# A change to a kernel

A Trainium2 kernel in raw Bass. Each change is traced through the code before it is run; then its result is given, and at the end why.

## The inputs

The reference program's inputs, by name, type and shape:

~~~text
L0_attn_x: float32 [4, 512, 128]
L0_attn_W_in: float32 [128, 512]
L0_attn_conv_w: float32 [256, 1, 4]
L0_attn_conv_b: float32 [256]
L0_attn_W_x: float32 [256, 32]
L0_attn_W_dt: float32 [256, 256]
L0_attn_b_dt: float32 [256]
L0_attn_A_log: float32 [16]
L0_attn_D: float32 [256]
L0_attn_W_out: float32 [256, 128]
L0_ffn_w_fc: float32 [512, 128]
L0_ffn_b_fc: float32 [512]
L0_ffn_w_proj: float32 [128, 512]
L0_ffn_b_proj: float32 [128]
~~~

## The kernel

This version passes the check below.

~~~python
import concourse.bass as bass
from concourse import mybir
from contextlib import ExitStack
def mamba_gated_ffn_kernel(
    nc: bass.Bass,
    x: bass.AP,
    W_in: bass.AP,
    conv_w: bass.AP,
    conv_b: bass.AP,
    W_x: bass.AP,
    W_dt: bass.AP,
    b_dt: bass.AP,
    A_log: bass.AP,
    D: bass.AP,
    W_out: bass.AP,
    w_fc: bass.AP,
    b_fc: bass.AP,
    w_proj: bass.AP,
    b_proj: bass.AP,
    out: bass.AP,
):
    f32 = mybir.dt.float32
    i32 = mybir.dt.int32
    bf16 = mybir.dt.bfloat16
    ALU = mybir.AluOpType
    ACT = mybir.ActivationFunctionType
    AXX = mybir.AxisListType.X
    P = 128
    B, S, DM = x.shape
    DI = W_dt.shape[0]
    NH = DI // P
    NS = A_log.shape[0]
    TAPS = conv_w.shape[2]
    PAD = TAPS - 1
    HID = w_fc.shape[0]
    KC = HID // P
    TB = S // P
    NB = B * TB
    QB = 32
    M_BITS = 3
    MAGIC = 1.5 * 2.0 ** (23 - M_BITS)
    EXP_MASK = 0x7F800000
    SIGN_OFF = 0x7FFFFFFF
    TINY = 2.0 ** -126
    EPS = 1e-5
    SPLIT = 3
    R = 2 * NS
    x_v = x.rearrange("b (k p) m -> b p k m", p=P)
    out_v = out.rearrange("b (k p) m -> b p k m", p=P)
    ctx = ExitStack()
    with ctx:
        def sb(name, shape, dt=f32):
            return ctx.enter_context(nc.sbuf_tensor(name, shape, dt))
        def sem(name):
            return ctx.enter_context(nc.semaphore(name))
        win = sb("win", [P, 2 * DI])
        wk = sb("wk", [P, TAPS, DI])
        taps = sb("taps", [P, NH, TAPS])
        cb = sb("cb", [P, NH])
        wx3 = sb("wx3", [P, NH, SPLIT, R])
        wdt = sb("wdt", [P, NH, DI])
        bdt = sb("bdt", [P, NH])
        alog = sb("alog", [P, NS])
        aexp = sb("aexp", [P, NS])
        aneg = sb("aneg", [P, NS])
        dskip = sb("dskip", [P, NH])
        diagd = sb("diagd", [P, NH, P])
        wout = sb("wout", [P, NH, DM])
        wfc = sb("wfc", [P, KC, DM])
        wpj = sb("wpj", [P, HID])
        wam = sb("wam", [P, 2 * HID // QB])
        wmg = sb("wmg", [P, 2 * HID // QB])
        wq = sb("wq", [P, 2, HID], bf16)
        wqT = sb("wqT", [P, 2, HID], bf16)
        bias = sb("bias", [SPLIT, HID + DM])
        bhi = sb("bhi", [SPLIT, 2, HID + DM], bf16)
        bres = sb("bres", [SPLIT, 2, HID + DM])
        later = sb("later", [SPLIT, 2])
        bsp = sb("bsp", [SPLIT, HID + DM], bf16)
        ones3 = sb("ones3", [SPLIT, P], bf16)
        ident = sb("ident", [P, P])
        identb = sb("identb", [P, P], bf16)
        sel = sb("sel", [SPLIT * R, R, P], bf16)
        xt = sb("xt", [P, NB, DM])
        xn = sb("xn", [P, NB, DM])
        stat = sb("stat", [P, NB, 6])
        mv = sb("mv", [P, NB, 2])
        std = sb("std", [P, NB])
        rstd = sb("rstd", [P, NB])
        eps = sb("eps", [P, 2])
        xam = sb("xam", [P, NB * DM // QB])
        xmg = sb("xmg", [P, NB * DM // QB])
        xqs = sb("xqs", [P, 2, NB, DM], bf16)
        xq, xqT = xqs[:, 0, :, :], xqs[:, 1, :, :]
        xnT = sb("xnT", [P, B * (PAD + S)])
        xnTb = xnT[:, :].rearrange("p (b s) -> p b s", b=B)
        xc = sb("xc", [P, NH, B, S])
        sz = sb("sz", [P, NH, B, S])
        dts = sb("dts", [P, NH, B, S])
        spv = sb("spv", [P, NH, B, S])
        dtu = spv
        bct = sb("bct", [2 * R, S])
        parts = sb("parts", [SPLIT * R, B, S], bf16)
        hf = sb("hf", [P, 2, TB, HID])
        ham = sb("ham", [P, 2, TB * HID // QB])
        hmg = sb("hmg", [P, 2, TB * HID // QB])
        hq = sb("hq", [P, 2, TB, HID], bf16)
        hqT = sb("hqT", [P, TB, KC, P], bf16)
        g = xn
        cw = hq[:, 0, :, :].rearrange("p a c -> p (a c)").bitcast(f32)
        wtmp = hqT[:, :, :, :].rearrange("p a c t -> p (a c t)").bitcast(f32)
        RB, RH, RC = 4, 2, 4
        bsb = sb("bsb", [P, RB, S])
        dbu = sb("dbu", [P, RB, NH * S])
        hb = xnT[:, 0:RH * NH * S].rearrange("p (r s) -> p r s", r=RH)
        hc = hf[:, :, :, :].rearrange("p a t m -> p (a t m)").rearrange("p (r s) -> p r s", r=RC)
        xin = dbu[:, :, :].rearrange("p r s -> p (r s)")[:, 0:(B - 1) * NH * (PAD + S)].rearrange(
            "p (b h s) -> p b h s", b=B - 1, h=NH)
        yg = sb("yg", [P, NH, S])
        ps = ctx.enter_context(nc.psum_tensor("ps", [P, 8, S], f32))
        ld_x = [sem(f"ld_x{b}") for b in range(B)]
        ld_in = sem("ld_in")
        ld_w = sem("ld_w")
        s_id = sem("s_id")
        s_ident = sem("s_ident")
        s_sel = sem("s_sel")
        s_wk = sem("s_wk")
        s_wm = sem("s_wm")
        s_hm = sem("s_hm")
        s_dtu = sem("s_dtu")
        s_dbu = sem("s_dbu")
        s_v = sem("s_v")
        s_var = sem("s_var")
        s_xn = sem("s_xn")
        s_xmg = sem("s_xmg")
        s_xq = sem("s_xq")
        s_wmg = sem("s_wmg")
        s_wq = sem("s_wq")
        s_bsp = sem("s_bsp")
        s_aneg = sem("s_aneg")
        s_diag = sem("s_diag")
        s_pad = sem("s_pad")
        s_conv = sem("s_conv")
        s_parts = sem("s_parts")
        s_abs = sem("s_abs")
        s_dt = sem("s_dt")
        s_hmg = sem("s_hmg")
        s_hq = sem("s_hq")
        s_scan = sem("s_scan")
        s_hc = sem("s_hc")
        s_yfree = sem("s_yfree")
        s_og = sem("s_og")
        s_res = sem("s_res")
        s_std = sem("s_std")
        s_tev = sem("s_tev")
        s_u = sem("s_u")
        s_mev = sem("s_mev")
        s_vev = sem("s_vev")
        s_hi = sem("s_hi")
        s_gev = sem("s_gev")
        s_g = sem("s_g")
        s_aexp = sem("s_aexp")
        s_spe = sem("s_spe")
        s_ln = sem("s_ln")
        s_bsb = sem("s_bsb")
        s_da = sem("s_da")
        s_tps = sem("s_tps")
        s_mps = sem("s_mps")
        s_vps = sem("s_vps")
        s_bcps = sem("s_bcps")
        s_gps = sem("s_gps")
        s_bps = sem("s_bps")
        s_cps = sem("s_cps")
        s_sum = sem("s_sum")
        s_ops = sem("s_ops")
        s_out = sem("s_out")
        T_BANK, M_BANK, BC_BANK, V_BANK, G_BANK = (0, 1), (2, 3, 4), (5, 1, 5, 4), (6, 7), 0
        DA_BANK, BB_BANK, CB_BANK, Y_BANK, O_BANK = 0, 3, (4, 5), 6, 2
        CREDIT_SCAN, CREDIT_B, CREDIT_SUM = NH * RB, RB, NH * RC
        CREDIT_DA = CREDIT_SCAN - NH + 1
        LEAD, LEAD_COPY = 5, 2
        GATE_AT, PROJ_AT, FINAL_AT = 1, 3, 9
        SKIP_AT = 9
        SILU_AT, STEPS_AT = 15, 13
        BACK_AT = 1
        BACK_LAG = 4
        T_W, T_XQ = B, B + 2
        M_STEPS = ["in0", "in1", "in2", "in3", "fc0", "fc1", "fc2", "fc3"]
        V_STEPS = ["dt0", "dt1", "dt2", "hq0", "dt3", "hq1", "hq2", "hq3"]
        BACK = 2
        BACK_STEPS = [(b, j) for b in range(BACK, B) for j in range(NH + 1)]
        M_SLOTS, V_SLOTS = 2 * NH, NH
        assert M_SLOTS == TB and V_SLOTS == TB * KC // 8
        def in_part(b, i):
            return (i + NH) % M_SLOTS if b == 0 else i
        def m_slot(step, j):
            return M_SLOTS * M_STEPS.index(step) + j
        def v_slot(step, j):
            return V_SLOTS * V_STEPS.index(step) + j
        def conv_done(b, k, j):
            return ((b - 1) * TAPS + k) * NH + j + 1
        def back_step(n):
            k, off = divmod(n - BACK_AT, 2)
            return BACK_STEPS[k] if off == 0 and 0 <= k < len(BACK_STEPS) else None
        def tbank(i):
            return ps[:, T_BANK[i % 2], :]
        def mbank(i):
            return ps[:, M_BANK[i % 3], :]
        def vbank(i):
            return ps[:, V_BANK[i % 2], :]
        def flat(ap):
            return ap.rearrange("p a c -> p (a c)")
        def blocks(ap):
            return ap.rearrange("p (a c) -> p a c", c=QB)
        def spread(ap):
            return ap.unsqueeze(2).broadcast_to([ap.shape[0], ap.shape[1], QB])
        block = ctx.enter_context(nc.Block())
        IN_LOADS = [
            (win[:, :], W_in),
            (cw, conv_w.rearrange("d o k -> o (d k)").broadcast_to([P, DI * TAPS])),
            (cb[:, :], conv_b.rearrange("(h p) -> p h", p=P)),
            (taps[:, :, :], conv_w.rearrange("(h p) o k -> p h (o k)", p=P)),
        ]
        W_LOADS = [
            (wfc[:, :, :], w_fc.rearrange("(c p) k -> p c k", p=P)),
            (wpj[:, :], w_proj),
            (bias[:, 0:HID], b_fc.unsqueeze(0).broadcast_to([SPLIT, HID])),
            (bias[:, HID:HID + DM], b_proj.unsqueeze(0).broadcast_to([SPLIT, DM])),
            (wdt[:, :, :], W_dt.rearrange("(h p) n -> p h n", p=P)),
            (bdt[:, :], b_dt.rearrange("(h p) -> p h", p=P)),
            (alog[:, :], A_log.unsqueeze(0).broadcast_to([P, NS])),
            (dskip[:, :], D.rearrange("(h p) -> p h", p=P)),
            (wout[:, :, :], W_out.rearrange("(h p) n -> p h n", p=P)),
        ] + [(wx3[:, :, k, :], W_x.rearrange("(h p) n -> p h n", p=P)) for k in range(SPLIT)]
        IN_LOADED, LOADED = 16 * len(IN_LOADS), 16 * len(W_LOADS)
        @block.sync
        def _(sp):
            with nc.allow_non_contiguous_dma(reason="per-channel vectors, one element per partition"):
                sp.dma_start(xt[:, 0:TB, :], x_v[0]).then_inc(ld_x[0], 16)
                for dst, src in IN_LOADS:
                    sp.dma_start(dst, src).then_inc(ld_in, 16)
                for b in range(1, B):
                    sp.dma_start(xt[:, b * TB:(b + 1) * TB, :], x_v[b]).then_inc(ld_x[b], 16)
                for dst, src in W_LOADS:
                    sp.dma_start(dst, src).then_inc(ld_w, 16)
            for b in range(B):
                sp.wait_ge(s_res, b + 1)
                sp.dma_start(out_v[b], xt[:, b * TB:(b + 1) * TB, :]).then_inc(s_out, 16)
            sp.wait_ge(s_out, 16 * B)
        @block.gpsimd
        def _(pool):
            pool.memset(ident[:, :], 0.0).then_inc(s_id, 1)
            pool.memset(ones3[:, :], 1.0).then_inc(s_id, 1)
            pool.wait_ge(s_id, 1)
            pool.affine_select(out=ident[:, :], in_=ident[:, :], compare_op=ALU.not_equal, fill=1.0, base=0,
                               pattern=[[-1, P]], channel_multiplier=1).then_inc(s_ident, 1)
            pool.wait_ge(s_ident, 1)
            pool.tensor_copy(identb[:, :], ident[:, :]).then_inc(s_ident, 1)
            pool.wait_ge(ld_in, IN_LOADED)
            pool.tensor_tensor(wk[:, :, :], win[:, 0:DI].unsqueeze(1).broadcast_to([P, TAPS, DI]),
                               cw.rearrange("p (d k) -> p k d", k=TAPS), ALU.mult).then_inc(s_wk, 1)
            pool.wait_ge(s_wmg, 1)
            pool.tensor_tensor(blocks(wtmp[:, 0:HID]), blocks(flat(wfc[:, :, :])), spread(wmg[:, 0:HID // QB]),
                               ALU.add).then_inc(s_wm, 1)
            pool.tensor_tensor(blocks(wtmp[:, HID:2 * HID]), blocks(wpj[:, :]), spread(wmg[:, HID // QB:]),
                               ALU.add).then_inc(s_wm, 1)
            pool.memset(sel[:, :, :], 0.0).then_inc(s_id, 1)
            pool.wait_ge(s_id, 3)
            for k in range(SPLIT):
                pool.affine_select(out=sel[:, :, :], in_=sel[:, :, :], compare_op=ALU.not_equal, fill=1.0,
                                   base=-R * k, pattern=[[-1, R], [0, P]], channel_multiplier=1).then_inc(s_sel, 1)
                pool.wait_ge(s_sel, k + 1)
            for b in range(B):
                pool.wait_ge(s_hmg, b + 1)
                pool.tensor_tensor(blocks(flat(hf[:, b % 2, :, :])), blocks(flat(hf[:, b % 2, :, :])), spread(hmg[:, b % 2, :]),
                                   ALU.add).then_inc(s_hm, 1)
                if b == 0:
                    pool.wait_ge(s_wk, 1)
                if b >= 2:
                    pool.wait_ge(s_vps, v_slot(f"hq{b - 2}", V_SLOTS - 1) + 1)
                pool.wait_ge(s_hm, b + 1)
                pool.tensor_tensor(blocks(flat(hq[:, b % 2, :, :])), blocks(flat(hf[:, b % 2, :, :])),
                                   spread(hmg[:, b % 2, :]), ALU.subtract).then_inc(s_hq, 1)
            def dbu_unit(b, n, unit, ready):
                pool.wait_ge(s_dtu, ready)
                pool.wait_ge(s_bsb, unit)
                pool.tensor_tensor(dbu[:, n % RB, :].rearrange("p (h s) -> p h s", h=NH), dtu[:, :, b, :],
                                   bsb[:, n % RB, :].unsqueeze(1).broadcast_to([P, NH, S]),
                                   ALU.mult).then_inc(s_dbu, 1)
            for n in range(NS):
                dbu_unit(0, n, n + 1, 1)
            with pool.Fori(1, B) as b:
                for n in range(NS):
                    dbu_unit(b, n, pool.snap(pool.to_reg(b * NS + (n + 1))), B)
        @block.scalar
        def _(act):
            act.wait_ge(s_pad, 2)
            act.activation(eps[:, 1:2], eps[:, 0:1], ACT.Sqrt).then_inc(s_std, 1)
            def deviation(b):
                act.wait_ge(s_var, b + 1)
                act.activation(std[:, b * TB:(b + 1) * TB], mv[:, b * TB:(b + 1) * TB, 1], ACT.Sqrt,
                               bias=eps[:, 0:1]).then_inc(s_std, 1)
            def t_out(i, dst, src):
                act.wait_ge(s_tps, i + 1)
                act.activation(dst, src, ACT.Copy).then_inc(s_tev, 1)
            def x_out(b):
                t_out(b, xnTb[:, b, PAD:PAD + S], tbank(b))
            def silus(b):
                for at in range(2 * NH):
                    i, j = m_slot(f"in{b}", at), in_part(b, at)
                    act.wait_ge(s_mps, i + 1)
                    if j < NH and b >= 1:
                        act.activation(xin[:, b - 1, j, PAD:PAD + S], mbank(i), ACT.Copy).then_inc(s_mev, 1)
                    elif j < NH:
                        act.activation(xc[:, j, b, :], mbank(i), ACT.Silu, bias=cb[:, j:j + 1]).then_inc(s_mev, 1)
                    else:
                        act.activation(sz[:, j - NH, b, :], mbank(i), ACT.Silu).then_inc(s_mev, 1)
            def conv_silu(b):
                for j in range(NH):
                    act.wait_ge(s_conv, conv_done(b, TAPS - 1, j))
                    act.activation(xc[:, j, b, :], xc[:, j, b, :], ACT.Silu, bias=cb[:, j:j + 1]).then_inc(s_u, 1)
            def gelus(b):
                if b >= 2:
                    act.wait_ge(s_hq, b - 1)
                for j in range(TB):
                    i = m_slot(f"fc{b}", j)
                    act.wait_ge(s_mps, i + 1)
                    act.activation(hf[:, b % 2, j, :], mbank(i), ACT.Gelu).then_inc(s_mev, 1)
            def hq_out(b, j):
                i = v_slot(f"hq{b}", j)
                src = vbank(i) if b < BACK else ps[:, O_BANK, :]
                act.wait_ge(s_vps, i + 1)
                act.activation(hqT[:, 2 * j:2 * j + 2, :, :],
                               src.bitcast(bf16).rearrange("p (a c t) -> p a c t", a=2, c=KC),
                               ACT.Copy).then_inc(s_vev, 1)
            def g_out(b):
                act.wait_ge(s_gps, b + 1)
                act.activation(g[:, b * TB:(b + 1) * TB, :],
                               ps[:, G_BANK if b < BACK else O_BANK, :].rearrange("p (a c) -> p a c", c=DM),
                               ACT.Copy).then_inc(s_gev, 1)
            def bc_out(b):
                act.wait_ge(s_bcps, b + 1)
                act.activation(parts[:, b, :], ps[0:SPLIT * R, BC_BANK[b], :], ACT.Copy).then_inc(s_hi, 1)
            def dt_out(b):
                for j in range(NH):
                    i = v_slot(f"dt{b}", j)
                    act.wait_ge(s_vps, i + 1)
                    act.activation(spv[:, j, b, :], vbank(i), ACT.Identity, bias=bdt[:, j:j + 1]).then_inc(s_vev, 1)
            def sp_exp(b):
                act.wait_ge(s_abs, b + 1)
                act.activation(dts[:, :, b, :], dts[:, :, b, :], ACT.Exp, scale=-1.0).then_inc(s_spe, 1)
            def sp_ln(b):
                act.wait_ge(s_spe, b + 1)
                act.activation(dts[:, :, b, :], dts[:, :, b, :], ACT.Ln, bias=1.0).then_inc(s_ln, 1)
            def silu_ffn():
                act.wait_ge(s_gev, B)
                act.activation(g[:, :, :], g[:, :, :], ACT.Silu).then_inc(s_g, 1)
            def b_copy(unit, n):
                act.wait_ge(s_bps, unit + 1)
                act.activation(bsb[:, n % RB, :], ps[:, BB_BANK, :], ACT.Copy).then_inc(s_bsb, 1)
            deviation(0)
            x_out(0)
            deviation(1)
            x_out(1)
            deviation(2)
            deviation(3)
            act.wait_ge(ld_in, IN_LOADED)
            silus(0)
            x_out(2)
            silus(1)
            x_out(3)
            silus(2)
            silus(3)
            for k in range(2):
                t_out(T_W + k, wqT[:, k, :], tbank(T_W + k).bitcast(bf16)[:, 0:HID])
            for b in range(B):
                t_out(T_XQ + b, xqT[:, b * TB:(b + 1) * TB, :],
                      tbank(T_XQ + b).bitcast(bf16)[:, 0:S].rearrange("p (a c) -> p a c", c=P))
            conv_silu(1)
            gelus(0)
            gelus(1)
            act.wait_ge(ld_w, LOADED)
            dt_out(0)
            bc_out(0)
            conv_silu(2)
            conv_silu(3)
            dt_out(1)
            gelus(2)
            dt_out(2)
            gelus(3)
            for j in range(V_SLOTS):
                hq_out(0, j)
            bc_out(1)
            dt_out(3)
            act.activation(aexp[:, :], alog[:, :], ACT.Exp).then_inc(s_aexp, 1)
            sp_exp(0)
            g_out(0)
            sp_exp(1)
            sp_exp(2)
            for j in range(V_SLOTS):
                hq_out(1, j)
            sp_exp(3)
            sp_ln(0)
            bc_out(2)
            g_out(1)
            sp_ln(1)
            b_copy(0, 0)
            sp_ln(2)
            bc_out(3)
            b_copy(1, 1)
            sp_ln(3)
            def batch(b, last, reg):
                for n in range(NS):
                    ahead = n + LEAD_COPY
                    if not (reg or last) and back_step(n - BACK_LAG):
                        batch_of, j = back_step(n - BACK_LAG)
                        if j < V_SLOTS:
                            hq_out(batch_of, j)
                        else:
                            g_out(batch_of)
                    if n == SILU_AT and not (reg or last):
                        silu_ffn()
                    if ahead < NS or not last:
                        b_copy(b * NS + ahead, ahead)
                    for j in range(NH):
                        seen = b * (NH * NS) + (NH * n + j + CREDIT_DA)
                        if reg:
                            seen = act.snap(act.to_reg(seen))
                        act.wait_ge(s_aneg, 1)
                        act.wait_ge(s_scan, seen)
                        act.activation(ps[:, DA_BANK + j, 1:S], dts[:, j, b, 1:S], ACT.Exp,
                                       scale=aneg[:, n:n + 1]).then_inc(s_da, 1)
            act.wait_ge(s_dt, 1)
            batch(0, False, False)
            act.wait_ge(s_dt, B)
            with act.Fori(1, B - 1) as b:
                batch(b, False, True)
            batch(B - 1, True, False)
        @block.vector
        def _(v):
            chain = [0]
            def link(ins):
                chain[0] += 1
                ins.then_inc(s_v, 1)
            def linked():
                v.wait_ge(s_v, chain[0])
            v.memset(xnTb[:, :, 0:PAD], 0.0).then_inc(s_pad, 1)
            v.memset(xin[:, :, :, 0:PAD], 0.0)
            v.memset(eps[:, 0:1], EPS).then_inc(s_pad, 1)
            def stats(b):
                v.wait_ge(ld_x[b], 16)
                for k in range(b * TB, (b + 1) * TB):
                    link(v.bn_stats(stat[:, k, :], xt[:, k, :]))
                linked()
                for k in range(b * TB, (b + 1) * TB):
                    last = v.bn_aggr(mv[:, k, :], stat[:, k, :])
                last.then_inc(s_var, 1)
            def normalise(b):
                v.wait_ge(s_std, b + 2)
                link(v.reciprocal(rstd[:, b * TB:(b + 1) * TB], std[:, b * TB:(b + 1) * TB]))
                v.wait_ge(s_var, b + 1)
                linked()
                for k in range(b * TB, (b + 1) * TB):
                    v.tensor_scalar(xn[:, k, :], xt[:, k, :], mv[:, k, 0:1], rstd[:, k:k + 1],
                                    ALU.subtract, ALU.mult).then_inc(s_xn, 1)
            for b in range(B):
                stats(b)
                normalise(b)
            def exponent(am, mg, done):
                link(v.tensor_scalar(am.bitcast(i32), am.bitcast(i32), EXP_MASK, None, ALU.bitwise_and))
                linked()
                v.tensor_scalar(mg, am, TINY, MAGIC, ALU.max, ALU.mult).then_inc(done, 1)
            v.wait_ge(ld_w, LOADED)
            link(v.tensor_reduce(wam[:, 0:HID // QB], blocks(flat(wfc[:, :, :])), AXX, ALU.max,
                                 apply_absolute_value=True))
            link(v.tensor_reduce(wam[:, HID // QB:], blocks(wpj[:, :]), AXX, ALU.max, apply_absolute_value=True))
            linked()
            exponent(wam[:, :], wmg[:, :], s_wmg)
            v.wait_ge(s_xn, NB)
            link(v.tensor_reduce(xam[:, :], blocks(flat(xn[:, :, :])), AXX, ALU.max, apply_absolute_value=True))
            linked()
            exponent(xam[:, :], xmg[:, :], s_xmg)
            v.wait_ge(s_xmg, 1)
            link(v.tensor_tensor(blocks(flat(hf[:, 0, :, :])), blocks(flat(xn[:, :, :])), spread(xmg[:, :]), ALU.add))
            linked()
            v.tensor_tensor(blocks(flat(xq)), blocks(flat(hf[:, 0, :, :])), spread(xmg[:, :]), ALU.subtract).then_inc(s_xq, 1)
            v.wait_ge(s_wm, 2)
            v.wait_ge(s_wmg, 1)
            for k in range(2):
                v.tensor_tensor(blocks(wq[:, k, :]), blocks(wtmp[:, k * HID:(k + 1) * HID]),
                                spread(wmg[:, k * (HID // QB):(k + 1) * (HID // QB)]),
                                ALU.subtract).then_inc(s_wq, 1)
            v.wait_ge(s_ident, 1)
            link(v.tensor_scalar(later[:, 0:1], ident[0:SPLIT, 0:1], 1.0, None, ALU.subtract))
            link(v.tensor_scalar(later[:, 1:2], ident[0:SPLIT, 2:3], -1.0, None, ALU.mult))
            res = bias
            for k in range(SPLIT - 1):
                link(v.tensor_copy(bhi[:, k, :], res[:, :] if k == 0 else res))
                linked()
                link(v.scalar_tensor_tensor(bres[:, k, :], bhi[:, k, :], later[:, k:k + 1],
                                            res[:, :] if k == 0 else res, ALU.mult, ALU.add))
                linked()
                res = bres[:, k, :]
            v.tensor_copy(bsp[:, :], res).then_inc(s_bsp, 1)
            def conv(b):
                for k in range(TAPS):
                    for j in range(NH):
                        src = xin[:, b - 1, j, k:k + S]
                        if k == 0:
                            v.wait_ge(s_mev, m_slot(f"in{b}", j) + 1)
                            ins = v.tensor_scalar(xc[:, j, b, :], src, taps[:, j, 0:1], None, ALU.mult)
                        else:
                            v.wait_ge(s_conv, conv_done(b, k - 1, j))
                            ins = v.scalar_tensor_tensor(xc[:, j, b, :], src, taps[:, j, k:k + 1], xc[:, j, b, :],
                                                         ALU.mult, ALU.add)
                        ins.then_inc(s_conv, 1)
            for k in range(NH):
                diag = v.tensor_scalar(diagd[:, k, :], ident[:, :], dskip[:, k:k + 1], None, ALU.mult)
            diag.then_inc(s_diag, 1)
            def hidden_exponents(b):
                v.wait_ge(s_mev, m_slot(f"fc{b}", TB - 1) + 1)
                link(v.tensor_reduce(ham[:, b % 2, :], blocks(flat(hf[:, b % 2, :, :])), AXX, ALU.max,
                                     apply_absolute_value=True))
                if b >= 2:
                    v.wait_ge(s_hq, b - 1)
                linked()
                exponent(ham[:, b % 2, :], hmg[:, b % 2, :], s_hmg)
            def split(b):
                v.wait_ge(s_hi, b + 1)
                link(v.tensor_tensor(bct[:, :], ps[0:2 * R, BC_BANK[b], :], parts[0:2 * R, b, :], ALU.subtract))
                linked()
                link(v.tensor_copy(parts[0:2 * R, b, :], bct[:, :]))
                linked()
                link(v.tensor_tensor(bct[0:R, :], bct[0:R, :], parts[0:R, b, :], ALU.subtract))
                linked()
                v.tensor_copy(parts[0:R, b, :], bct[0:R, :]).then_inc(s_parts, 1)
            def magnitude(b):
                v.wait_ge(s_vev, v_slot(f"dt{b}", NH - 1) + 1)
                v.tensor_scalar(dts[:, :, b, :].bitcast(i32), spv[:, :, b, :].bitcast(i32), SIGN_OFF, None,
                                ALU.bitwise_and).then_inc(s_abs, 1)
            def time_steps(b):
                v.wait_ge(s_ln, b + 1)
                v.scalar_tensor_tensor(dts[:, :, b, :], spv[:, :, b, :], 0.0, dts[:, :, b, :],
                                       ALU.max, ALU.add).then_inc(s_dt, 1)
                v.wait_ge(s_dt, b + 1)
                v.tensor_tensor(dtu[:, :, b, :], dts[:, :, b, :], xc[:, :, b, :], ALU.mult).then_inc(s_dtu, 1)
            conv(1)
            conv(2)
            hidden_exponents(0)
            conv(3)
            hidden_exponents(1)
            magnitude(0)
            split(0)
            magnitude(1)
            hidden_exponents(2)
            magnitude(2)
            hidden_exponents(3)
            v.wait_ge(s_parts, 1)
            split(1)
            magnitude(3)
            v.wait_ge(s_aexp, 1)
            v.tensor_scalar(aneg[:, :], aexp[:, :], -1.0, None, ALU.mult).then_inc(s_aneg, 1)
            time_steps(0)
            v.wait_ge(s_parts, 2)
            split(2)
            v.wait_ge(s_gev, BACK)
            v.wait_ge(s_parts, 2)
            v.memset(ps[:, DA_BANK:DA_BANK + NH, 0:1], 0.0).then_inc(s_scan, CREDIT_SCAN)
            v.memset(yg[:, 0, 0:1], 0.0).then_inc(s_dbu, CREDIT_B)
            v.memset(yg[:, 0, 1:2], 0.0).then_inc(s_yfree, NH)
            v.memset(yg[:, 0, 2:3], 0.0).then_inc(s_sum, CREDIT_SUM)
            v.wait_ge(s_parts, B - 1)
            split(B - 1)
            v.wait_ge(s_mev, M_SLOTS * len(M_STEPS))
            def scan(b, n, j):
                if j == 0:
                    v.wait_ge(s_dbu, b * NS + n + 1 + CREDIT_B)
                v.wait_ge(s_da, b * (NH * NS) + NH * n + j + 1)
                v.tensor_tensor_scan(hb[:, n % RH, j * S:(j + 1) * S], ps[:, DA_BANK + j, :],
                                     dbu[:, n % RB, j * S:(j + 1) * S],
                                     0.0, ALU.mult, ALU.add).then_inc(s_scan, 1)
            def product(b, n, j):
                if j == 0:
                    v.wait_ge(s_cps, b * NS + n + 1)
                v.wait_ge(s_scan, b * (NH * NS) + NH * n + j + 1 + CREDIT_SCAN)
                v.wait_ge(s_sum, b * (NH * NS) + NH * n + j + 1)
                v.tensor_tensor(hc[:, n % RC, j * S:(j + 1) * S], hb[:, n % RH, j * S:(j + 1) * S],
                                ps[:, CB_BANK[n % 2], :], ALU.mult).then_inc(s_hc, 1)
            def gate(b):
                v.wait_ge(s_sum, (b + 1) * (NH * NS) + CREDIT_SUM)
                for j in range(NH):
                    v.tensor_tensor(yg[:, j, :], sz[:, j, b, :], ps[:, Y_BANK + j, :], ALU.mult).then_inc(s_yfree, 1)
            def final(b):
                v.wait_ge(s_g, 1)
                v.wait_ge(s_ops, b * TB + TB)
                gb, xb = g[:, bass.ds(b * TB, TB), :], xt[:, bass.ds(b * TB, TB), :]
                v.tensor_tensor(gb, gb, ps[:, O_BANK, :].rearrange("p (a c) -> p a c", c=DM),
                                ALU.mult).then_inc(s_og, 1)
                v.wait_ge(s_og, b + 1)
                v.tensor_tensor(xb, xb, gb, ALU.add).then_inc(s_res, 1)
            def batch(b, first):
                for n in range(NS):
                    for j in range(NH):
                        if n >= RH or not first:
                            v.wait_ge(s_hc, b * (NH * NS) + NH * (n - RH) + j + 1)
                        scan(b, n, j)
                        if n >= 1:
                            product(b, n - 1, j)
                        elif not first:
                            product(b - 1, NS - 1, j)
                    if first and n == 0:
                        time_steps(1)
                    if first and n == STEPS_AT:
                        for later_batch in range(2, B):
                            time_steps(later_batch)
                    if n == GATE_AT and not first:
                        gate(b - 1)
                    if n == FINAL_AT and not first:
                        final(b - 1)
            batch(0, True)
            with v.Fori(1, B) as b:
                batch(b, False)
            for j in range(NH):
                product(B - 1, NS - 1, j)
            gate(B - 1)
            final(B - 1)
        @block.tensor
        def _(pe):
            def x_turn(b):
                pe.wait_ge(s_xn, TB * (b + 1))
                if b >= 2:
                    pe.wait_ge(s_tev, b - 1)
                for k in range(TB):
                    mm = pe.transpose(tbank(b)[:, k * P:(k + 1) * P], xn[:, b * TB + k, :], ident[:, :])
                mm.then_inc(s_tps, 1)
            def m_free(i):
                if i >= len(M_BANK):
                    pe.wait_ge(s_mev, i - len(M_BANK) + 1)
            def v_free(i):
                if i >= len(V_BANK):
                    pe.wait_ge(s_vev, i - len(V_BANK) + 1)
            def in_proj(b):
                pe.wait_ge(s_tev, b + 1)
                for at in range(2 * NH):
                    i, j = m_slot(f"in{b}", at), in_part(b, at)
                    m_free(i)
                    if j < NH and b == 0:
                        if j == 0:
                            pe.wait_ge(s_wk, 1)
                        for k in range(TAPS):
                            mm = pe.matmul(mbank(i), wk[:, k, j * P:(j + 1) * P], xnTb[:, b, k:k + S],
                                           start=(k == 0), stop=(k == TAPS - 1))
                    else:
                        mm = pe.matmul(mbank(i), win[:, j * P:(j + 1) * P], xnTb[:, b, PAD:PAD + S],
                                       start=True, stop=True)
                    mm.then_inc(s_mps, 1)
            def turn(i, srcs):
                pe.wait_ge(s_tev, i - 1)
                dst = tbank(i).bitcast(bf16)
                for k, src in enumerate(srcs):
                    mm = pe.transpose(dst[:, k * P:(k + 1) * P], src, identb[:, :])
                mm.then_inc(s_tps, 1)
            def fc(b):
                pe.wait_ge(s_tev, T_XQ + b + 1)
                for j in range(TB):
                    i = m_slot(f"fc{b}", j)
                    m_free(i)
                    pe.matmul(mbank(i), ones3[:, :], bsp[:, 0:HID], start=True, stop=False)
                    pe.matmul(mbank(i), xqT[:, b * TB + j, :], wqT[:, 0, :], start=False,
                              stop=True).then_inc(s_mps, 1)
            def hq_turn(b, j):
                pe.wait_ge(s_hq, b + 1)
                i = v_slot(f"hq{b}", j)
                if b < BACK:
                    v_free(i)
                    dst = vbank(i).bitcast(bf16)
                else:
                    pe.wait_ge(s_vev, i)
                    pe.wait_ge(s_gev, b)
                    dst = ps[:, O_BANK, :].bitcast(bf16)
                for a in range(2):
                    for c in range(KC):
                        o = (a * KC + c) * P
                        mm = pe.transpose(dst[:, o:o + P], hq[:, b % 2, 2 * j + a, c * P:(c + 1) * P], identb[:, :])
                mm.then_inc(s_vps, 1)
            def proj(b):
                pe.wait_ge(s_vev, v_slot(f"hq{b}", V_SLOTS - 1) + 1)
                if b >= 1:
                    pe.wait_ge(s_gev, b)
                else:
                    pe.wait_ge(s_tev, T_XQ + B)
                for t in range(TB):
                    dst = ps[:, G_BANK if b < BACK else O_BANK, t * DM:(t + 1) * DM]
                    pe.matmul(dst, ones3[:, :], bsp[:, HID:HID + DM], start=True, stop=False)
                    for c in range(KC):
                        mm = pe.matmul(dst, hqT[:, t, c, :], wqT[:, 1, c * P:(c + 1) * P],
                                       start=False, stop=(c == KC - 1))
                mm.then_inc(s_gps, 1)
            def u_ready(b):
                if b >= 1:
                    pe.wait_ge(s_u, NH * b)
                else:
                    pe.wait_ge(s_mev, m_slot(f"in{b}", 2 * NH - 1) + 1)
            def bc(b):
                u_ready(b)
                if b >= 2:
                    pe.wait_ge(s_parts, b - 1)
                for k in range(NH):
                    mm = pe.matmul(ps[0:SPLIT * R, BC_BANK[b], :], wx3[:, k, :, :].rearrange("p a r -> p (a r)"),
                                   xc[:, k, b, :], start=(k == 0), stop=(k == NH - 1))
                mm.then_inc(s_bcps, 1)
            def dt(b):
                u_ready(b)
                for j in range(NH):
                    i = v_slot(f"dt{b}", j)
                    v_free(i)
                    for k in range(NH):
                        mm = pe.matmul(vbank(i), wdt[:, k, j * P:(j + 1) * P], xc[:, k, b, :],
                                       start=(k == 0), stop=(k == NH - 1))
                    mm.then_inc(s_vps, 1)
            def spread_b(b, n):
                pe.matmul(ps[:, BB_BANK, :], sel[:, n, :], parts[:, b, :], start=True, stop=True).then_inc(s_bps, 1)
            pe.wait_ge(s_ident, 2)
            x_turn(0)
            x_turn(1)
            pe.wait_ge(ld_in, IN_LOADED)
            in_proj(0)
            x_turn(2)
            in_proj(1)
            x_turn(3)
            in_proj(2)
            in_proj(3)
            for k in range(2):
                pe.wait_ge(s_wq, k + 1)
                turn(T_W + k, [wq[:, k, c * P:(c + 1) * P] for c in range(KC)])
            pe.wait_ge(s_xq, 1)
            for b in range(B):
                turn(T_XQ + b, [xq[:, b * TB + k, :] for k in range(TB)])
            pe.wait_ge(s_bsp, 1)
            pe.wait_ge(s_id, 2)
            fc(0)
            fc(1)
            dt(0)
            bc(0)
            dt(1)
            fc(2)
            dt(2)
            fc(3)
            for j in range(V_SLOTS):
                hq_turn(0, j)
            bc(1)
            dt(3)
            proj(0)
            for j in range(V_SLOTS):
                hq_turn(1, j)
            bc(2)
            proj(1)
            pe.wait_ge(s_mev, M_SLOTS * len(M_STEPS))
            pe.wait_ge(s_parts, 1)
            pe.wait_ge(s_sel, SPLIT)
            spread_b(0, 0)
            bc(3)
            pe.wait_ge(s_bsb, 1)
            spread_b(0, 1)
            def spread_c(b, n):
                pe.matmul(ps[:, CB_BANK[n % 2], :], sel[:, NS + n, :], parts[:, b, :],
                          start=True, stop=True).then_inc(s_cps, 1)
            def skip(b, j):
                pe.matmul(ps[:, Y_BANK + j, :], diagd[:, j, :], xc[:, j, b, :], start=False, stop=False,
                          skip_group_check=True)
            def add_up(n, j):
                pe.matmul(ps[:, Y_BANK + j, :], ident[:, :], hc[:, n % RC, j * S:(j + 1) * S],
                          start=(n == 0), stop=(n == NS - 1), skip_group_check=True).then_inc(s_sum, 1)
            def out_proj(b, t):
                pe.wait_ge(s_yfree, (b + 2) * NH)
                for k in range(NH):
                    mm = pe.matmul(ps[:, O_BANK, t * DM:(t + 1) * DM], yg[:, k, t * P:(t + 1) * P],
                                   wout[:, k, :], start=(k == 0), stop=(k == NH - 1))
                mm.then_inc(s_ops, 1)
            def batch(b, last, first=False):
                for n in range(NS):
                    ahead = n + LEAD
                    if ahead < NS or not last:
                        pe.wait_ge(s_bsb, b * NS + ahead)
                        spread_b(b + ahead // NS, ahead % NS)
                    ahead = n + len(CB_BANK)
                    if ahead < NS or not last:
                        pe.wait_ge(s_hc, b * (NH * NS) + NH * (n + 1))
                        spread_c(b + ahead // NS, ahead % NS)
                    if n == 0:
                        pe.wait_ge(s_yfree, (b + 1) * NH)
                    for j in range(NH):
                        pe.wait_ge(s_hc, b * (NH * NS) + NH * n + j + 1)
                        add_up(n, j)
                    if SKIP_AT <= n < SKIP_AT + NH:
                        skip(b, n - SKIP_AT)
                    if first and back_step(n):
                        batch_of, j = back_step(n)
                        if j < V_SLOTS:
                            hq_turn(batch_of, j)
                        else:
                            proj(batch_of)
                    if PROJ_AT <= n < PROJ_AT + TB and not first:
                        out_proj(b - 1, n - PROJ_AT)
            for n in range(LEAD_COPY, LEAD):
                pe.wait_ge(s_bsb, n)
                spread_b(0, n)
                if n == LEAD_COPY:
                    pe.wait_ge(s_parts, B)
                    for m in range(len(CB_BANK)):
                        spread_c(0, m)
            pe.wait_ge(s_vev, v_slot(f"hq{BACK}", 0))
            pe.wait_ge(s_diag, 1)
            batch(0, False, first=True)
            with pe.Fori(1, B - 1) as b:
                batch(b, False)
            batch(B - 1, True)
            for t in range(TB):
                out_proj(B - 1, t)
_INS = ['L0_attn_x', 'L0_attn_W_in', 'L0_attn_conv_w', 'L0_attn_conv_b', 'L0_attn_W_x', 'L0_attn_W_dt',
        'L0_attn_b_dt', 'L0_attn_A_log', 'L0_attn_D', 'L0_attn_W_out', 'L0_ffn_w_fc', 'L0_ffn_b_fc',
        'L0_ffn_w_proj', 'L0_ffn_b_proj']
_OUTS = [((4, 512, 128), 'float32')]
def kernel(**inputs):
    import numpy as _np
    import concourse.bacc as _bacc
    from concourse import mybir as _mybir
    from concourse.bass_utils import run_bass_kernel_spmd as _run
    nc = _bacc.Bacc("TRN2", target_bir_lowering=False, num_devices=1)
    arrays, args = {}, []
    for name in _INS:
        a = _np.ascontiguousarray(inputs[name])
        arrays[f"in_{name}_dram"] = a
        args.append(nc.dram_tensor(f"in_{name}_dram", a.shape, _mybir.dt.from_np(a.dtype), kind="ExternalInput").ap())
    for i, (shape, dtype) in enumerate(_OUTS):
        dt = _mybir.dt.from_np(_np.dtype(dtype))
        args.append(nc.dram_tensor(f"out_{i}_dram", shape, dt, kind="ExternalOutput").ap())
    mamba_gated_ffn_kernel(nc, *args)
    r = _run(nc, [arrays], core_ids=[0])
    got = tuple(r.results[0][f"out_{i}_dram"] for i in range(len(_OUTS)))
    return got[0]
~~~

## The check

Each version is built for the chip and then run in the instruction-level simulator with its race detector on. The run must end, and the outputs must be finite and agree with the reference within bounds. A version can fail by a data race, a semaphore race, a deadlock, NaN or inf, wrong values, a read of memory that it has not written, or a refusal by the build. The simulator fills memory that was never written with NaN and refuses most reads of bytes that still belong to an earlier tile. The race detector takes semaphore waits and drains, with what follows from them, as order. Queue order serves between TensorE's matmuls and transposes, except in the row-tile case below; on another engine it does not order a compute instruction's write after an earlier compute instruction's read, whatever the distance. It also counts as data races, when nothing orders them, two engines on one PSUM bank and 32-partition quadrant, reads included; two matmuls from different row tiles of one tiling mode into one bank and quadrant; and two Pool instructions in which different Q7 cores both read or both write the same 16 partitions, the cores being counted from each operand's start partition. A wait on an engine's compute instruction covers its earlier compute instructions. Most reads of SBUF or PSUM bytes last written under another tensor's name are refused, padding included.

## Change 1, to the kernel above

~~~diff
--- before.py
+++ after.py
@@ -178,11 +178,11 @@
         DA_BANK, BB_BANK, CB_BANK, Y_BANK, O_BANK = 0, 3, (4, 5), 6, 2
         CREDIT_SCAN, CREDIT_B, CREDIT_SUM = NH * RB, RB, NH * RC
         CREDIT_DA = CREDIT_SCAN - NH + 1
-        LEAD, LEAD_COPY = 5, 2
+        LEAD, LEAD_COPY = 4, 2
         GATE_AT, PROJ_AT, FINAL_AT = 1, 3, 9
         SKIP_AT = 9
         SILU_AT, STEPS_AT = 15, 13
-        BACK_AT = 1
+        BACK_AT = 0
         BACK_LAG = 4
         T_W, T_XQ = B, B + 2
         M_STEPS = ["in0", "in1", "in2", "in3", "fc0", "fc1", "fc2", "fc3"]
@@ -579,13 +579,14 @@
                 v.tensor_tensor_scan(hb[:, n % RH, j * S:(j + 1) * S], ps[:, DA_BANK + j, :],
                                      dbu[:, n % RB, j * S:(j + 1) * S],
                                      0.0, ALU.mult, ALU.add).then_inc(s_scan, 1)
-            def product(b, n, j):
-                if j == 0:
-                    v.wait_ge(s_cps, b * NS + n + 1)
-                v.wait_ge(s_scan, b * (NH * NS) + NH * n + j + 1 + CREDIT_SCAN)
-                v.wait_ge(s_sum, b * (NH * NS) + NH * n + j + 1)
-                v.tensor_tensor(hc[:, n % RC, j * S:(j + 1) * S], hb[:, n % RH, j * S:(j + 1) * S],
-                                ps[:, CB_BANK[n % 2], :], ALU.mult).then_inc(s_hc, 1)
+            def product(b, n):
+                v.wait_ge(s_cps, b * NS + n + 1)
+                v.wait_ge(s_scan, b * (NH * NS) + NH * (n + 1) + CREDIT_SCAN)
+                v.wait_ge(s_sum, b * (NH * NS) + NH * (n + 1))
+                v.tensor_tensor(hc[:, n % RC, :].rearrange("p (h s) -> p h s", h=NH),
+                                hb[:, n % RH, :].rearrange("p (h s) -> p h s", h=NH),
+                                ps[:, CB_BANK[n % 2], :].unsqueeze(1).broadcast_to([P, NH, S]),
+                                ALU.mult).then_inc(s_hc, 1)
             def gate(b):
                 v.wait_ge(s_sum, (b + 1) * (NH * NS) + CREDIT_SUM)
                 for j in range(NH):
@@ -600,14 +601,14 @@
                 v.tensor_tensor(xb, xb, gb, ALU.add).then_inc(s_res, 1)
             def batch(b, first):
                 for n in range(NS):
+                    if n >= RH or not first:
+                        v.wait_ge(s_hc, b * NS + (n - RH) + 1)
                     for j in range(NH):
-                        if n >= RH or not first:
-                            v.wait_ge(s_hc, b * (NH * NS) + NH * (n - RH) + j + 1)
                         scan(b, n, j)
-                        if n >= 1:
-                            product(b, n - 1, j)
-                        elif not first:
-                            product(b - 1, NS - 1, j)
+                    if n >= 1:
+                        product(b, n - 1)
+                    elif not first:
+                        product(b - 1, NS - 1)
                     if first and n == 0:
                         time_steps(1)
                     if first and n == STEPS_AT:
@@ -620,8 +621,7 @@
             batch(0, True)
             with v.Fori(1, B) as b:
                 batch(b, False)
-            for j in range(NH):
-                product(B - 1, NS - 1, j)
+            product(B - 1, NS - 1)
             gate(B - 1)
             final(B - 1)
         @block.tensor
@@ -779,18 +779,18 @@
                 mm.then_inc(s_ops, 1)
             def batch(b, last, first=False):
                 for n in range(NS):
+                    ahead = n + len(CB_BANK)
+                    if ahead < NS or not last:
+                        pe.wait_ge(s_hc, b * NS + (n + 1))
+                        spread_c(b + ahead // NS, ahead % NS)
                     ahead = n + LEAD
                     if ahead < NS or not last:
                         pe.wait_ge(s_bsb, b * NS + ahead)
                         spread_b(b + ahead // NS, ahead % NS)
-                    ahead = n + len(CB_BANK)
-                    if ahead < NS or not last:
-                        pe.wait_ge(s_hc, b * (NH * NS) + NH * (n + 1))
-                        spread_c(b + ahead // NS, ahead % NS)
                     if n == 0:
                         pe.wait_ge(s_yfree, (b + 1) * NH)
                     for j in range(NH):
-                        pe.wait_ge(s_hc, b * (NH * NS) + NH * n + j + 1)
+                        pe.wait_ge(s_hc, b * NS + (n + 1))
                         add_up(n, j)
                     if SKIP_AT <= n < SKIP_AT + NH:
                         skip(b, n - SKIP_AT)
~~~

### Trace

**Step 1. The hunks in order.**
- `LEAD` goes from 5 to 4 (touches `s_bps`, `s_bsb`, bank 3). `BACK_AT` goes from 1 to 0, which moves `hq_turn`/`proj` for batches 2 and 3 on TensorE and `hq_out`/`g_out` on ScalarE (bank 2, `hqT`, `s_vps`, `s_vev`, `s_gps`, `s_gev`).
- `product(b, n)` covers both j in one VectorE instruction over [P, NH, S], and `s_hc` rises by 1 per n instead of NH.
- VectorE `batch`: the `s_hc` wait for `hb` comes once per n, then two scans, then one product. The tail product becomes one call.
- TensorE `batch`: `spread_c` goes ahead of `spread_b`, and the `s_hc` thresholds are rescaled.

**Step 2. Sizes.** `M_SLOTS == TB` gives NH = 2 with S = 512 and TB = 4. `V_SLOTS == TB*KC//8` gives KC = 4 and HID = 512. NS comes from `A_log`; `SILU_AT = 15` must be reached, and `SPLIT * R` = 6·NS must fit 128 partitions, so NS = 16 is taken. `CREDIT_SCAN` = 8, `CREDIT_DA` = 7, `CREDIT_SUM` = 8.

**Step 3. Is any `s_hc` threshold left in the old unit?** The users of `s_hc` are the VectorE wait `b * NS + (n - RH) + 1`, the `spread_c` wait `b * NS + (n + 1)`, and the `add_up` wait `b * NS + (n + 1)`. ScalarE, Pool and sync have none. There are 64 products in all (15 in batch 0, 16 in each of three loop trips, one at the tail), and the last `add_up` waits for 64. The count is consistent.

**Step 4. Is the new operand legal?** The output is `hc[:, n % RC, :]` and in0 is `hb[:, n % RH, :]`, both 1024 elements viewed as [P, 2, 512]. in1 is one PSUM bank, 512 fp32, with a middle step of 0. Only one input is in PSUM, which the Trainium skill's PSUM page requires for VectorE. The later dims stay inside the partition row. The repeat is only on a read, and `bsb` is broadcast in the same form. Values and roundings are those of the two old multiplies.

**Step 5. `hb`: can a scan overwrite what a product still reads?** Scan n writes `hb[n % 2]`, which product n-2 read.
- n = 2, b = 0: wait `s_hc` >= 1, product 0 complete.
- n = 9: wait >= 8, product 7 complete.
- b = 1, n = 0: wait >= 15, product (0,14), issued at the end of the previous trip n = 15.
- b = 1, n = 1: wait >= 16, product (0,15), issued in trip n = 0.

Each wait names an instruction already queued ahead of it. The read side has `s_scan >= b*32 + 2(n+1) + 8`, that is both scans of n. Both directions carry a semaphore, so queue order is not relied on.

**Step 6. `hc`: is the whole slot free?** Product n writes `hc[n % 4]` for both j. It waits `s_sum >= b*32 + 2(n+1)`. With credit 8, product 4 waits for 10, which is two `add_up` calls, both of n = 0. Product 3 waits for 8, the credit alone. At b = 1, n = 0 the value is 34, so 26 adds, through (0,12), whose slot is 0. For the first write over `hf`, Pool's reads for `hq` precede `dbu_unit(0, 0)`; scan 0 waits for that unit through `s_dbu`, and product 0 waits for scan 0. That write is ordered too.

**Step 7. C banks 4 and 5.** `spread_c(n + 2)` writes the bank product n read, after `s_hc >= b*16 + n + 1`. Product n+1 reads the other bank. Product n waits `s_cps >= n + 1`. The initial pair waits `s_parts >= B`, after the last read of bank 4 by `split(3)`. No same-bank overlap remains.

**Step 8. B bank 3 under `LEAD` = 4.** Before the loop units 0 to 3 are spread; `spread_b(u)` waits `s_bsb >= u`, so copies 0 to u-1 have finished. In the loop unit n+4 waits for n+4 copies. At n = 12 the unit is (b+1, 0), threshold 16(b+1). The last batch stops at n = 11: 4 + 48 + 12 = 64 spreads against 64 copies. The slots `bsb[n % 4]` and `dbu[n % 4]` depend on ScalarE waits: copy n+2 follows the `s_scan` wait of trip n-1, which shows scan n-2 complete and hence `dbu` unit n-2. `LEAD` does not enter that argument.

**Step 9. Can the shorter lead and the new order deadlock?** TensorE trip n first needs product n, which VectorE issues in trip n+1 after scan n+1. That scan needs `s_da` from ScalarE trip n+1, which stands behind `b_copy(n + 3)`. That copy needs `spread_b(n + 3)`, issued by TensorE in trip n-1. For n = 0 it is unit 3, issued before the loop. The next wait, `s_bsb >= n + 4`, asks for the same copy n+3, already passed. So the lead of 4 is just sufficient, including at the batch edge: trip (b-1, 15) issues `spread_b(b, 3)`, needed by `da(b, 1)`.

**Step 10. `gate` at the edge.** VectorE at (b, 1) issues product (b, 0), then waits for all adds of b-1. Product (b, 0) needs `spread_c(b, 0)` from trip (b-1, 14). Add (b-1, 15) needs product (b-1, 15), issued at (b, 0), and `s_bsb` for copy (b, 2), from ScalarE trip (b, 0). None of these waits on `gate`. TensorE trip (b, 0) waits for `s_yfree` only after its spreads. `final` at n = 9 needs `out_proj` in trip 6, which needs product 6, issued in VectorE trip 7. The chain moves.

**Step 11. `BACK_AT` = 0.** TensorE steps fall on n = 0, 2, 4, 6, 8, 10; ScalarE steps on 4, 6, ..., 14. For n = 0 to 3 ScalarE gets a negative k, hence None. `g_out(3)` at 14 precedes `silu_ffn` at 15.
- n = 0: `hq_turn(2, 0)` waits `s_hq >= 3`, `s_vev >= 12`, `s_gev >= 2`. All 12 earlier evacuations and both `g_out` come before ScalarE's loop. Bank 2 was released by the wait on all 32 `s_mev`.
- n = 2: `hq_turn(2, 1)` needs `s_vev >= 13`, from ScalarE trip 4. Reaching it needs copy 5 (`spread_b(5)`, TensorE trip 1) and scan 2 (whose `da(2)` needs copy 4, spread in trip 0).
- n = 6: `hq_turn(3, 0)` needs `s_gev >= 3`, from ScalarE trip 8, which needs copy 9, spread in trip 5, and scan 6.

In general TensorE trip n needs ScalarE trip n+2 to start, which needs `spread_b(n + 3)` from trip n-1. That holds.

**Step 12. `hqT` and bank 2 data.** `hq_out(2, 0)` overwrites `hqT` after `s_vps >= 13`, an increment by a transpose issued behind `proj(1)`; TensorE matmuls complete in program order, as the Trainium skill's tensor engine page says. `proj(2)` waits `s_vev >= 14`. `out_proj(0, ·)` in batch 1 follows `g_out(3)` through ScalarE's later exps, the scans and `s_hc`.

**Step 13. Semaphore races.** `s_hc` is raised by VectorE alone. For `s_sum`, the thresholds 2 to 8 fit within the credit, and TensorE's first add needs product 0, which itself waited for the credit. No new ambiguity appears.

**Step 14. Weighing.** No fault was found. The riskiest new access is the fused product's write of both halves of `hc`, closed by `v.wait_ge(s_sum, b * (NH * NS) + NH * (n + 1))`. The narrowest liveness point is `LEAD` = 4, closed by `spread_b(n + 3)` having been issued a trip earlier. The forecast is that the version passes.

Verdict before the run: it passes the check (chance of passing: 92 in 100).

### Result

The version passed the check.

## Why change 1 passed

A near version deadlocked:

~~~text
DeadlockException: Deadlock detected!
simulate(): machine quiescent with 44 timeline(s) still parked — deadlock:
  core 0 I-1508: parked on SemWait { wait: SyncWait { sync_type: semaphore, id: 148, ant_name: Some("s_da"), wait_mode: sem_ge_imm, wait_value: Some(31), wait_reg: None }, receive_overhead_ns: 7 }
  core 0 I-203: parked on SemWait { wait: SyncWait { sync_type: semaphore, id: 147, ant_name: Some("s_bsb"), wait_mode: sem_ge_reg, wait_value: None, wait_reg: Some("Pool_Pool_tmp_197_snap_199") }, receive_overhead_ns: 35 }
[cut]
~~~

From that version to this one (the hunks that bear on the fault; 4 others are left out):

~~~diff
--- before.py
+++ after.py
@@ -179,9 +179,9 @@
         CREDIT_SCAN, CREDIT_B, CREDIT_SUM = NH * RB, RB, NH * RC
         CREDIT_DA = CREDIT_SCAN - NH + 1
-        LEAD, LEAD_COPY = 5, 2
+        LEAD, LEAD_COPY = 4, 2
         GATE_AT, PROJ_AT, FINAL_AT = 1, 3, 9
         SKIP_AT = 9
         SILU_AT, STEPS_AT = 15, 13
-        BACK_AT = 2
+        BACK_AT = 0
         BACK_LAG = 4
         T_W, T_XQ = B, B + 2
~~~

The easiest place to break is the hand-off of batches 2 and 3. ScalarE runs a back step only where `back_step(n - BACK_LAG)` returns one, while `silu_ffn()` at `n == SILU_AT` waits `s_gev >= B`, that is 4. The six steps fall on ScalarE trips `BACK_AT + 4` to `BACK_AT + 14`. With `BACK_AT = 0` those are 4 to 14, so `g_out(3)` is issued one trip before `silu_ffn()` at 15. The passing kernel's `BACK_AT = 1` puts it at 15, still ahead of `silu_ffn()` in program order.

The near version's `BACK_AT = 2` puts it at 16, outside `range(NS)` with NS = 16. `g_out(3)` is never emitted, `s_gev` stops at 3, and ScalarE stays in `silu_ffn()` before its trip-15 copy and exponentials. VectorE's `scan(0, 15, 0)` then waits for 2·15 + 0 + 1 = 31, exactly the printed `s_da` value. Pool starves on `s_bsb`. The ScalarE wait is in the cut part, so that link is inferred from the code.

`LEAD = 4` also holds: copy n+3 needs `spread_b` of unit n+3, issued in TensorE trip n-1 or before the loop. The deciding rule, a wait needs its increment emitted, comes from the code.

On a chip. No chip run of this version is shown, and a pass in the simulator leaves that open.

The trace in hindsight. The forecast was right. Step 11 decided it: ScalarE steps on 4 to 14, with `g_out(3)` ahead of `silu_ffn`. Recounted: 15 + 48 + 1 = 64 products, 4 + 48 + 12 = 64 spreads, threshold 34 less credit 8 = 26 adds, and `s_vev` 12, 13 and 14 for the back steps of batch 2. The pass settles in the simulator the doubts about the fused product's broadcast operand and about `LEAD` = 4.

To carry over. When work is placed on loop trips by an offset plus a lag, compute the last trip on every engine and check that it lies inside the loop and ahead of any wait that counts all of its increments.
